# A change to a kernel

A Trainium2 kernel in raw Bass. Each change is traced through the code before it is run; then its result is given, and at the end why.

## The inputs

From the reference program:

~~~python
kernel_name = 'mk_cond_resid_d2_seqx_r8_08b205'
~~~

The reference program's inputs, by name, type and shape:

~~~text
x: float32 [128, 32, 256]
cond_2048: float32 [128, 256]
L0_cond_W_emb: float32 [256, 512]
L0_cond_b_emb: float32 [512]
L0_cond_g_norm: float32 [256]
L0_cond_W_qkv: float32 [256, 768]
L0_cond_g_q: float32 [16]
L0_cond_g_k: float32 [16]
L0_cond_W_out: float32 [256, 256]
L1_cond_W_ih: float32 [256, 768]
L1_cond_W_hh: float32 [256, 768]
L1_cond_b_ih: float32 [768]
L1_cond_b_hh: float32 [768]
~~~

## The kernel

This version passes the check below. Parts that the changes do not touch are left out, as marked.

~~~python
from contextlib import ExitStack
import concourse.bass as bass
from concourse import mybir
F32 = mybir.dt.float32
F32R = mybir.dt.float32r
ALU = mybir.AluOpType
ACT = mybir.ActivationFunctionType
AX_X = mybir.AxisListType.X
P = 128
B, T, D = 128, 32, 256
HEADS, DH = 16, 16
KC = D // P
GB = P // T
NG = B // GB
HC = HEADS // KC
# ... lines 16 to 24 stand in the diff
    ctx = ExitStack()
    with ctx:
        def sb(name, shape, dt=F32):
            return ctx.enter_context(nc.sbuf_tensor(name, shape, dt))
        def bank(name):
            return ctx.enter_context(nc.psum_tensor(name, [P, BANK], F32))
        def sem(name):
            return ctx.enter_context(nc.semaphore(name))
        ident = sb("ident", [P, P])
# ... lines 34 to 37 left out
        wqkv_hi = sb("wqkv_hi", [P, KC, 3 * D], F32R)
        wqkv_lo = sb("wqkv_lo", [P, KC, 3 * D], F32R)
# ... lines 40 to 57 left out
        x_in = sb("x_in", [P, NG, D])
        square_x = sb("square_x", [P, D])
        xhat = sb("xhat", [P, 2, D])
        xmod = sb("xmod", [P, 2, D])
        xn = sb("xn", [P, 2, D])
        xn_hi = sb("xn_hi", [P, 2, D], F32R)
        xn_lo = sb("xn_lo", [P, 2, D], F32R)
# ... lines 65 to 71 stand in the diff
        newton_b = sb("newton_b", [P, 2, NS])
        rs = sb("rs", [P, 2, NS])
        qkn = sb("qkn", [P, 2, 2 * D])
        kT = sb("kT", [P, 2, D])
        qT = sb("qT", [P, 4, D])
        k_diag = sb("k_diag", [P, 2, KC * GB, HC, T])
        v_diag = sb("v_diag", [P, 4, GB, HEADS, VW])
        row_max = sb("row_max", [P, 2, HEADS])
        logits = sb("logits", [P, 2, HEADS * T])
        probs = sb("probs", [P, 2, HEADS * T])
        probsT = sb("probsT", [P, 2, HEADS, T])
        inv_sum = sb("inv_sum", [P, 2, HEADS])
        o_sb = sb("o_sb", [P, 2, D])
        oT = sb("oT", [P, 2, D])
        oT_hi = sb("oT_hi", [P, 2, D], F32R)
        oT_lo = sb("oT_lo", [P, 2, D], F32R)
        x2 = sb("x2", [P, 2, D])
        x2T = sb("x2T", [P, KC * T * B])
# ... lines 90 to 100 left out
            sizes = {k: v for k, v in zip("abc", shape)}
            return flat.rearrange(f"p ({names}) -> p {names}", **sizes)
        r_g, z_g, omz, rh, npre, n_g, zh, zn = (gru_tile(KC, B) for _ in range(8))
# ... lines 104 to 110 stand in the diff
        vec_loaded = sem("vec_loaded")
        qkv_loaded = sem("qkv_loaded")
        wo_loaded = sem("wo_loaded")
# ... lines 114 to 129 left out
        wo_hi_ready = sem("wo_hi_ready")
        wo_ready = sem("wo_ready")
        wih_hi_ready = sem("wih_hi_ready")
# ... lines 133 to 141 stand in the diff
        rs_ready = sem("rs_ready")
        xhat_ready = sem("xhat_ready")
        xT_ps = sem("xT_ps")
        xmod_ready = sem("xmod_ready")
        xn_ready = sem("xn_ready")
        xn_hi_ready = sem("xn_hi_ready")
        xn_lo_ready = sem("xn_lo_ready")
        qk_ps = sem("qk_ps")
        v_ps = sem("v_ps")
        sq_ready = sem("sq_ready")
        qkn_ready = sem("qkn_ready")
        v_ready = sem("v_ready")
        qkT_ps = sem("qkT_ps")
        kT_ready = sem("kT_ready")
        qT_ready = sem("qT_ready")
        k_diag_ready = [sem("k_diag_ready0"), sem("k_diag_ready1")]
        s_ps = sem("s_ps")
        max_ready = sem("max_ready")
        logits_ready = sem("logits_ready")
        probs_ready = sem("probs_ready")
        probsT_ready = sem("probsT_ready")
        o_ps = sem("o_ps")
        inv_ready = sem("inv_ready")
        o_ready = sem("o_ready")
        oT_ready = sem("oT_ready")
        oT_hi_ready = sem("oT_hi_ready")
        oT_lo_ready = sem("oT_lo_ready")
        w_ps = sem("w_ps")
        x2_ready = sem("x2_ready")
        x2T_ps = sem("x2T_ps")
        x2T_ready = sem("x2T_ready")
# ... lines 173 to 185 left out
        y_ps = sem("y_ps")
        y_ready = sem("y_ready")
        out_done = [sem("out_done0"), sem("out_done1")]
        def group(base, u, lag, count=NG):
            g = base + (u - lag)
            if isinstance(g, int) and not 0 <= g < count:
                return None
            return g
        def later(g, n):
            return not isinstance(g, int) or g >= n
        def spread(g, slot):
            return (g - slot) * (8 * HC) + 16 * HC
        def pipeline(eng, body, last):
            for i in range(FIRST_LOOPED):
                body(i - i % UNROLL, i % UNROLL)
            with eng.Fori(FIRST_LOOPED // UNROLL, NG // UNROLL) as q:
                for u in range(UNROLL):
                    body(q * UNROLL, u)
            for i in range(NG, last + 1):
# ... lines 205 to 211 stand in the diff
        def pair_index(base, n):
            return (base // 4) * 2 + n if isinstance(base, int) else turn[0] * 2 + n
        def has_pair(base, n):
            return not isinstance(base, int) or base // 2 + n < T // 2
        def x2T_pair(u):
            return x2T[:, :].rearrange("p (c u n) -> p c u n", c=KC, n=2 * B)[:, :, u, :]
        turn = [0]
        def gru_steps(eng, body):
# ... lines 220 to 227 left out
        R_COL, Z_COL, IN_COL, HN_COL, SPARE_COL = 0, 2 * B, 0, 2 * B, 3 * B
        block = ctx.enter_context(nc.Block())
        @block.sync
        def _(sp):
# ... lines 232 to 237 left out
            sp.dma_start(stage_w[:, :, :], w_qkv.rearrange("(c p) n -> p c n", p=P)).then_inc(qkv_loaded, 16)
            load_x(1)
            sp.dma_start(stage_wo[:, :, :], w_out.rearrange("(c p) n -> p c n", p=P)).then_inc(wo_loaded, 16)
            load_x(2)
            sp.dma_start(w_hh_sb[:, :, :], w_hh.rearrange("(c p) n -> p c n", p=P)).then_inc(hh_loaded, 16)
            for i in range(3, len(x_loaded)):
                load_x(i)
            sp.wait_ge(wqkv_ready, 1)
# ... lines 246 to 260 stand in the diff
                    sp.wait_ge(x2T_ready, NG)
                    sp.dma_start(out[:, :, :].rearrange("b (u e) d -> b u (e d)", e=2)[:, q * 2 + slot, :],
                                 y_out[:, slot, :, :].rearrange("p e d -> p (e d)")).then_inc(out_done[slot], 16)
            for slot in range(2):
                sp.wait_ge(out_done[slot], 16 * (T // 4))
        @block.gpsimd
        def _(pool):
            pool.memset(ident[:, :], 0.0).then_inc(ident_zero, 1)
# ... lines 269 to 274 stand in the diff
                pool.wait_ge(wih_hi_ready, 1)
                pool.tensor_tensor(wih_lo[:, :, :], stage_w[:, :, :], wih_hi[:, :, :].bitcast(F32),
                                   ALU.subtract).then_inc(wih_ready, 1)
            def body(base, u):
                g = group(base, u, LAG_MOD)
                if g is not None:
                    slot = (u - LAG_MOD) % 2
                    shift = mod_shift[:, :, g, :].unsqueeze(3).broadcast_to([P, KC, GB, T])
                    pool.wait_ge(xmod_ready, g + 1)
                    if later(g, 2):
                        pool.wait_ge(xn_lo_ready, g - 1)
# ... lines 286 to 310 stand in the diff
                pool.tensor_tensor(pair_lo[:, slot, :, :], x2T_pair(u), pair_hi[:, slot, :, :].bitcast(F32),
                                   ALU.subtract).then_inc(pair_lo_ready, 1)
            split_pair(0, 0)
            split_pair(1, 1)
            def step(base, s):
                t = base + s
                for c in range(KC):
# ... lines 318 to 325 stand in the diff
                    pool.wait_ge(y_ps, t - 1)
# ... lines 327 to 332 stand in the diff
            act.dma_start(w_emb_sb[:, :, :], w_emb.rearrange("(c p) n -> p c n", p=P)).then_inc(emb_loaded, 16)
            for row, vector in ((0, b_ih), (6, b_hh), (12, b_emb), (16, g_norm)):
                n = vector.shape[0] // P
                act.dma_start(vec_rows[row:row + n, :], vector.rearrange("(n p) -> n p", p=P)).then_inc(vec_loaded, 16)
            for row, gain in ((18, g_q), (19, g_k)):
                act.dma_start(vec_rows[row:row + 1, :].rearrange("o (h d) -> o h d", d=DH),
                              gain.unsqueeze(0).unsqueeze(0).broadcast_to([1, HC, DH])).then_inc(vec_loaded, 16)
            act.preload_act_table_set("natural_log_exp_and_others")
            act.wait_ge(vec_ps, 1)
            act.copy(vec_cols[:, :], p_o[:, 0:20]).then_inc(vec_cols_ready, 1)
            act.wait_ge(condT_ps, 1)
            act.copy(h[:, 1, :, :], p_w[:, 0:KC * B].rearrange("p (c b) -> p c b", c=KC)).then_inc(condT_ready, 1)
# ... lines 345 to 350 stand in the diff
                    if isinstance(n, int):
# ... lines 352 to 361 stand in the diff
                if g is not None:
                    slot = (u - LAG_PV) % 2
                    act.wait_ge(logits_ready, g + 1)
# ... lines 365 to 448 stand in the diff
            def split_pair(u, slot):
                act.copy(pair_hi[:, slot, :, :], x2T_pair(u)).then_inc(pair_hi_ready, 1)
            split_pair(0, 0)
            split_pair(1, 1)
            def step(base, s):
                t = base + s
                pair_slot, e = s // 2, s % 2
                for c in range(KC):
# ... lines 457 to 463 left out
                    act.activation(omz[:, c, :], z_in, ACT.Sigmoid, bias=bneg[:, KC + c:KC + c + 1],
                                   scale=-1.0).then_inc(omz_ready[c], 1)
# ... lines 466 to 485 stand in the diff
            dve.memset(v_diag[:, :, :, :, :], 0.0).then_inc(diag_clear, 1)
            dve.wait_ge(diag_clear, 1)
            for b in range(GB):
                last = dve.memset(v_diag[T * b:T * b + T, :, b, :, DH:VW], 1.0)
            last.then_inc(ones_ready, 1)
            dve.wait_ge(vec_cols_ready, 1)
            dve.scalar_tensor_tensor(out=gqk[:, :], in0=gq_col, scalar=DH ** -0.5, in1=gk_col,
                                     op0=ALU.mult, op1=ALU.mult).then_inc(vec_ready, 1)
            dve.tensor_scalar(bemb1[:, :], bemb[:, 0:KC], 1.0, None, ALU.add).then_inc(vec_ready, 1)
# ... lines 495 to 508 left out
            def output_weights():
                dve.wait_ge(wo_loaded, 16)
                dve.wait_ge(ident_ready, 1)
                for c in range(KC):
                    last = dve.tensor_tensor(stage_wo[:, c, c * P:c * P + P], stage_wo[:, c, c * P:c * P + P],
                                             ident[:, :], ALU.add)
                last.then_inc(wo_sum, 1)
# ... lines 516 to 518 left out
                dve.tensor_tensor(wo_lo[:, :, :], stage_wo[:, :, :], wo_hi[:, :, :].bitcast(F32),
                                  ALU.subtract).then_inc(wo_ready, 1)
            def gru_biases():
                dve.tensor_tensor(bsum[:, :], bih[:, 0:2 * KC], bhh[:, 0:2 * KC], ALU.add).then_inc(gru_bias, 1)
# ... lines 523 to 545 stand in the diff
                    dve.wait_ge(xT_ps, g + 1)
# ... lines 547 to 620 stand in the diff
                for c in range(KC):
                    xnh = gru_bank(pair_slot, c, 1)
                    dve.wait_ge(r_ready[c], t + 1)
                    dve.scalar_tensor_tensor(out=rh[:, c, :], in0=xnh[:, HN_COL:HN_COL + B],
                                             scalar=bhh[:, 2 * KC + c:2 * KC + c + 1], in1=r_g[:, c, :],
                                             op0=ALU.add, op1=ALU.mult).then_inc(rh_ready[c], 1)
# ... lines 627 to 632 stand in the diff
                    dve.wait_ge(zh_ready[c], t + 1)
                    if later(t, 2):
# ... lines 635 to 640 stand in the diff
                terms = [(a[c], w[c]) for c in range(KC) for a, w in ((hi, whi), (hi, wlo), (lo, whi))]
                for i, (a, w) in enumerate(terms):
                    last = pe.matmul(dst, a, w, start=start and i == 0, stop=i == len(terms) - 1,
                                     skip_group_check=True)
                return last
            pe.wait_ge(ident_ready, 1)
            pe.wait_ge(vec_loaded, 16 * 6)
            pe.transpose(p_o[:, 0:20], vec_rows[:, :], ident[0:20, 0:20]).then_inc(vec_ps, 1)
            pe.wait_ge(cond_loaded, 16)
            for c in range(KC):
                last = pe.transpose(p_w[:, c * B:c * B + B], cond_sb[:, c * P:c * P + P], ident[:, :])
            last.then_inc(condT_ps, 1)
            pe.wait_ge(condT_ready, 1)
            pe.wait_ge(emb_loaded, 16)
            for m in range(2 * KC):
                for c in range(KC):
# ... lines 657 to 696 stand in the diff
                        .then_inc(w_ps, 1)
                g = group(base, u, LAG_PV)
                if g is not None:
                    pe.wait_ge(probsT_ready, g + 1)
                    pe.wait_ge(v_ready, g + 1)
                    if later(g, 1):
                        pe.wait_ge(o_ready, g)
                    for hq in range(HEADS // 4):
                        for j in range(4):
                            c, e = hq // 2, hq % 2
                            head = HC * c + 2 * j + e
                            dst = p_o[32 * j:32 * j + 32, 0:GB * HEADS // 4 * VW]\
                                .rearrange("p (b n f) -> p b n f", b=GB, f=VW)[:, :, hq, :]
# ... lines 710 to 748 stand in the diff
            def input_gates(slot, c, part):
                xhi = [pair_hi[:, slot, k, :] for k in range(KC)]
                xlo = [pair_lo[:, slot, k, :] for k in range(KC)]
                for name, col in ((("r", R_COL), ("z", Z_COL)), (("n", IN_COL),))[part]:
                    whi, wlo = gate(wih_hi, name, c), gate(wih_lo, name, c)
                    dst = gru_bank(slot, c, part)[:, col:col + 2 * B]
                    products(dst, whi, wlo, xhi, xlo, start=name != "z")
            def state_gates(s, c, k):
# ... lines 757 to 759 left out
                for name, dst in (("z", rz[:, Z_COL + e * B:Z_COL + e * B + B]), ("n", xnh[:, HN_COL:HN_COL + B]),
                                  ("r", rz[:, R_COL + e * B:R_COL + e * B + B])):
                    last = pe.matmul(dst, gate(w_hh_sb, name, c)[k], moving, start=name == "n" and k == 0,
# ... lines 763 to 820 left out
~~~

## The check

Each version is built for the chip and then run in the instruction-level simulator with its race detector on. The run must end, and the outputs must be finite and agree with the reference within bounds. A version can fail by a data race, a semaphore race, a deadlock, NaN or inf, wrong values, a read of memory that it has not written, or a refusal by the build. The simulator fills memory that was never written with NaN and refuses most reads of bytes that still belong to an earlier tile.

## Change 1, to the kernel above

~~~diff
--- before.py
+++ after.py
@@ -16,9 +16,16 @@
 BANK = 512
 VW = DH + 1
 RMS_EPS = 1e-6
-LAG_X, LAG_MOD, LAG_QKV, LAG_S, LAG_PV, LAG_OUT = 0, 1, 2, 4, 5, 6
+LAG_X = 0
+LAG_MOD = 1
+LAG_QK = 2
+LAG_V = LAG_QKT = 3
+LAG_S = 5
+LAG_PV = 6
+LAG_OUT = 7
+LAG_X2T = 8
 UNROLL = 4
-FIRST_LOOPED = 8
+FIRST_LOOPED = 12
 def adaptive_attention_gru(
     nc: bass.Bass, x, cond, w_emb, b_emb, g_norm, w_qkv, g_q, g_k, w_out, w_ih, w_hh, b_ih, b_hh, out,
 ):
@@ -65,7 +72,8 @@
         NS = 2 * HEADS + 1
         square_qk = sb("square_qk", [P, 2 * D])
         ss = sb("ss", [P, 2, NS])
-        ms = sb("ms", [P, 2, NS])
+        ms4 = sb("ms4", [P, 2, NS])
+        threes = sb("threes", [P, NS])
         ln_ms = sb("ln_ms", [P, 2, NS])
         rs0 = sb("rs0", [P, 2, NS])
         newton_a = sb("newton_a", [P, 2, NS])
@@ -104,7 +112,9 @@
         yT = gru_tile(2, KC, B)
         y_out = gru_tile(2, 2, D)
         banks = [bank(f"bank{i}") for i in range(8)]
-        p_xT, p_qk, p_v, p_qkT, p_s, p_o, p_w, p_x2T = banks
+        p_T, p_v, p_qkT, p_s, p_o, p_w = banks[0:6]
+        p_qk = banks[6:8]
+        p_xT, p_x2T = p_T[:, 0:D], p_T[:, D:2 * D]
         x_loaded = [sem(f"x_loaded{i}") for i in range(8)]
         cond_loaded = sem("cond_loaded")
         emb_loaded = sem("emb_loaded")
@@ -133,9 +143,10 @@
         wih_ready = sem("wih_ready")
         gru_bias = sem("gru_bias")
         gru_bias_ready = sem("gru_bias_ready")
+        threes_ready = sem("threes_ready")
         ssx_ready = sem("ssx_ready")
         ssqk_ready = sem("ssqk_ready")
-        ms_ready = sem("ms_ready")
+        ms4_ready = sem("ms4_ready")
         ln_ready = sem("ln_ready")
         rs0_ready = sem("rs0_ready")
         newton_step = sem("newton_step")
@@ -205,7 +216,7 @@
                 body(i - i % UNROLL, i % UNROLL)
         def norm_columns(n):
             if isinstance(n, int):
-                return (0 if n >= LAG_QKV else NS - 1), (NS if n < NG else NS - 1)
+                return (0 if n >= LAG_QK else NS - 1), (NS if n < NG else NS - 1)
             return 0, NS
         def gru_bank(pair_slot, chunk, part):
             return banks[4 * pair_slot + 2 * chunk + part]
@@ -246,15 +257,15 @@
             sp.dma_start(stage_w[:, :, :], w_ih.rearrange("(c p) n -> p c n", p=P)).then_inc(ih_loaded, 16)
             sp.wait_ge(ones_ready, 1)
             def body(base, u):
-                g = group(base, u, LAG_QKV)
-                if g is not None:
-                    slot = (u - LAG_QKV) % 2
+                g = group(base, u, LAG_QKT)
+                if g is not None:
+                    slot = (u - LAG_QKT) % 2
                     sp.wait_ge(kT_ready, g + 1)
                     for hd in range(HC):
                         rows = slice(DH * hd, DH * hd + DH)
                         sp.dma_start(k_diag[rows, slot, :, hd, :],
                                      kT[rows, slot, :].rearrange("p (j k) -> p j k", k=T)).then_inc(k_diag_ready[slot], 16)
-            pipeline(sp, body, NG - 1 + LAG_QKV)
+            pipeline(sp, body, NG - 1 + LAG_QKT)
             with sp.Fori(0, T // 4) as q:
                 for slot in range(2):
                     sp.wait_ge(y_ready, q * 4 + 2 * slot + 2)
@@ -269,6 +280,7 @@
             pool.wait_ge(ident_zero, 1)
             pool.affine_select(out=ident[:, :], in_=ident[:, :], compare_op=ALU.not_equal, fill=1.0, base=0,
                                pattern=[[-1, P]], channel_multiplier=1).then_inc(ident_ready, 1)
+            LATE_WEIGHTS = NG
             def split_late_weights():
                 pool.wait_ge(ih_loaded, 16)
                 pool.tensor_copy(wih_hi[:, :, :], stage_w[:, :, :]).then_inc(wih_hi_ready, 1)
@@ -286,25 +298,46 @@
                     pool.tensor_tensor(xn[:, slot, :].rearrange("p (c b t) -> p c b t", c=KC, b=GB),
                                        xmod[:, slot, :].rearrange("p (c b t) -> p c b t", c=KC, b=GB),
                                        shift, ALU.add).then_inc(xn_ready, 1)
-                    pool.wait_ge(xn_hi_ready, g + 1)
-                    if later(g, 2):
-                        pool.wait_ge(v_ps, g - 1)
-                    pool.tensor_tensor(xn_lo[:, slot, :], xn[:, slot, :], xn_hi[:, slot, :].bitcast(F32),
-                                       ALU.subtract).then_inc(xn_lo_ready, 1)
-                g = group(base, u, LAG_PV)
-                if g is not None:
-                    slot = (u - LAG_PV) % 2
-                    pool.wait_ge(oT_hi_ready, g + 1)
-                    if later(g, 2):
-                        pool.wait_ge(w_ps, g - 1)
+                o = group(base, u, LAG_OUT)
+                if o is not None:
+                    slot = (u - LAG_OUT) % 2
+                    pool.wait_ge(oT_hi_ready, o + 1)
+                    if later(o, 2):
+                        pool.wait_ge(w_ps, o - 1)
                     pool.tensor_tensor(oT_lo[:, slot, :].rearrange("p (c b t) -> p b c t", c=KC, b=GB),
                                        oT[:, slot, :].rearrange("p (b c t) -> p b c t", c=KC, b=GB),
                                        oT_hi[:, slot, :].bitcast(F32).rearrange("p (c b t) -> p b c t", c=KC, b=GB),
                                        ALU.subtract).then_inc(oT_lo_ready, 1)
-                if isinstance(base, int) and base + u == LAG_QKV:
+                if g is not None:
+                    slot = (u - LAG_MOD) % 2
+                    pool.wait_ge(xn_hi_ready, g + 1)
+                    if later(g, 2):
+                        pool.wait_ge(v_ps, g - 1)
+                    pool.tensor_tensor(xn_lo[:, slot, :], xn[:, slot, :], xn_hi[:, slot, :].bitcast(F32),
+                                       ALU.subtract).then_inc(xn_lo_ready, 1)
+                n = group(base, u, LAG_X, NG + LAG_QK)
+                if n is not None:
+                    nslot = u % 2
+                    lo, hi = norm_columns(n)
+                    y0, a, b = rs0[:, nslot, lo:hi], newton_a[:, nslot, lo:hi], newton_b[:, nslot, lo:hi]
+                    pool.wait_ge(rs0_ready, n + 1)
+                    pool.tensor_tensor(a, y0, y0, ALU.mult).then_inc(newton_step, 1)
+                    pool.wait_ge(newton_step, 3 * n + 1)
+                    pool.tensor_tensor(b, a, ms4[:, nslot, lo:hi], ALU.mult).then_inc(newton_step, 1)
+                    pool.wait_ge(newton_step, 3 * n + 2)
+                    pool.tensor_tensor(a, threes[:, lo:hi], b, ALU.subtract).then_inc(newton_step, 1)
+                    pool.wait_ge(newton_step, 3 * n + 3)
+                    if later(n, 2):
+                        pool.wait_ge(xhat_ready, min(n - 1, NG) if isinstance(n, int) else n - 1)
+                        if later(n, 2 + LAG_QK):
+                            pool.wait_ge(qkn_ready, n - 1 - LAG_QK)
+                    pool.tensor_tensor(rs[:, nslot, lo:hi], a, y0, ALU.mult).then_inc(rs_ready, 1)
+                if isinstance(base, int) and base + u == LATE_WEIGHTS:
                     split_late_weights()
+            pool.memset(threes[:, :], 3.0).then_inc(threes_ready, 1)
+            pool.wait_ge(threes_ready, 1)
             pool.wait_ge(mod_ready, 1)
-            pipeline(pool, body, NG - 1 + LAG_PV)
+            pipeline(pool, body, NG - 1 + LAG_OUT)
             pool.wait_ge(x2T_ready, NG)
             def split_pair(u, slot):
                 pool.wait_ge(pair_hi_ready, u + 1)
@@ -318,8 +351,6 @@
                     pool.wait_ge(z_ready[c], t + 1)
                     pool.tensor_tensor(zh[:, c, :], z_g[:, c, :], h[:, (s + 1) % 2, c, :],
                                        ALU.mult).then_inc(zh_ready[c], 1)
-                if s % 2 == 1 and has_pair(base, s // 2 + 2):
-                    split_pair(pair_index(base, s // 2 + 2), s // 2)
                 pool.wait_ge(h_ready[0], t + 1)
                 pool.wait_ge(h_ready[1], t + 1)
                 if later(t, 2):
@@ -327,6 +358,8 @@
                 pool.tensor_tensor(yT[:, s % 2, :, :], h[:, s % 2, :, :],
                                    x2T[:, :].rearrange("p (c t b) -> p c t b", c=KC, b=B)[:, :, t, :],
                                    ALU.add).then_inc(yT_ready, 1)
+                if s % 2 == 0 and has_pair(base, s // 2 + 2):
+                    split_pair(pair_index(base, s // 2 + 2), s // 2)
             gru_steps(pool, step)
         @block.scalar
         def _(act):
@@ -345,6 +378,11 @@
             act.wait_ge(qkv_loaded, 16)
             act.copy(wqkv_hi[:, :, :], stage_w[:, :, :]).then_inc(wqkv_hi_ready, 1)
             def body(base, u):
+                m = group(base, u, LAG_MOD)
+                if m is not None:
+                    act.wait_ge(rs_ready, m + 1)
+                    if later(m, 2):
+                        act.wait_ge(xT_ps, m - 1)
                 n = group(base, u, LAG_X)
                 nslot = u % 2
                 if n is not None:
@@ -352,10 +390,10 @@
                         if n % 4 == 0:
                             act.wait_ge(x_loaded[n // 4], 16)
                         if n == FIRST_LOOPED - 1:
-                            for loaded in x_loaded[2:]:
+                            for loaded in x_loaded[FIRST_LOOPED // 4:]:
                                 act.wait_ge(loaded, 16)
                     if later(n, 2):
-                        act.wait_ge(ms_ready, n - 1)
+                        act.wait_ge(ms4_ready, n - 1)
                     if later(n, 1):
                         act.wait_ge(ssx_ready, n)
                 g = group(base, u, LAG_PV)
@@ -365,84 +403,79 @@
                     if later(g, 2):
                         act.wait_ge(probsT_ready, g - 1)
                     act.activation(probs[:, slot, :], logits[:, slot, :], ACT.Exp).then_inc(probs_ready, 1)
+                if m is not None:
+                    mslot = (u - LAG_MOD) % 2
+                    act.activation(xhat[:, mslot, :], x_in[:, m, :], ACT.Copy,
+                                   scale=rs[:, mslot, NS - 1:NS]).then_inc(xhat_ready, 1)
                 if n is not None:
                     act.activation(square_x[:, :], x_in[:, n, :], ACT.Square, scale=(DH / D) ** 0.5,
                                    accum_out=ss[:, nslot, NS - 1:NS]).then_inc(ssx_ready, 1)
-                g = group(base, u, LAG_QKV)
+                g = group(base, u, LAG_QK)
                 if g is not None:
                     act.wait_ge(qk_ps, g + 1)
                     if later(g, 1):
                         act.wait_ge(ssqk_ready, g)
-                    act.activation(square_qk[:, :], p_qk[:, :], ACT.Square).then_inc(sq_ready, 1)
+                    act.activation(square_qk[:, :], p_qk[(u - LAG_QK) % 2][:, :], ACT.Square).then_inc(sq_ready, 1)
+                d = group(base, u, LAG_X2T)
+                if d is not None:
+                    act.wait_ge(x2T_ps, d + 1)
+                g = group(base, u, LAG_OUT)
+                if g is not None:
+                    slot = (u - LAG_OUT) % 2
+                    act.wait_ge(oT_ready, g + 1)
+                    if later(g, 2):
+                        act.wait_ge(w_ps, g - 1)
+                    act.copy(oT_hi[:, slot, :].rearrange("p (c b t) -> p b c t", c=KC, b=GB),
+                             oT[:, slot, :].rearrange("p (b c t) -> p b c t", c=KC, b=GB))\
+                       .then_inc(oT_hi_ready, 1)
+                if d is not None:
+                    act.copy(x2T[:, :].rearrange("p (c t g b) -> p c t g b", c=KC, t=T, b=GB)[:, :, :, d, :],
+                             p_x2T.rearrange("p (c b t) -> p c t b", c=KC, b=GB)).then_inc(x2T_ready, 1)
                 def values(sequences):
                     for b in sequences:
                         rows = slice(T * b, T * b + T)
-                        last = act.copy(v_diag[rows, (u - LAG_QKV) % 4, b, :, 0:DH],
+                        last = act.copy(v_diag[rows, (u - LAG_V) % 4, b, :, 0:DH],
                                         p_v[rows, 0:D].rearrange("p (h d) -> p h d", h=HEADS))
                     return last
-                if g is not None:
-                    act.wait_ge(v_ps, g + 1)
-                    if later(g, 4):
-                        act.wait_ge(o_ps, g - 3)
-                    if isinstance(g, int) and g == 0:
+                v = group(base, u, LAG_V)
+                if v is not None:
+                    act.wait_ge(v_ps, v + 1)
+                    if later(v, 4):
+                        act.wait_ge(o_ps, v - 3)
+                    if isinstance(v, int) and v == 0:
                         act.wait_ge(ones_ready, 2)
                     values(range(0, 2))
-                n = group(base, u, LAG_X, NG + LAG_QKV)
+                if m is not None:
+                    slot = (u - LAG_MOD) % 2
+                    act.wait_ge(xn_ready, m + 1)
+                    if later(m, 2):
+                        act.wait_ge(v_ps, m - 1)
+                    act.copy(xn_hi[:, slot, :], xn[:, slot, :]).then_inc(xn_hi_ready, 1)
+                n = group(base, u, LAG_X, NG + LAG_QK)
                 if n is not None:
                     lo, hi = norm_columns(n)
-                    act.wait_ge(ms_ready, n + 1)
-                    act.activation(ln_ms[:, nslot, lo:hi], ms[:, nslot, lo:hi], ACT.Ln).then_inc(ln_ready, 1)
+                    act.wait_ge(ms4_ready, n + 1)
+                    act.activation(ln_ms[:, nslot, lo:hi], ms4[:, nslot, lo:hi], ACT.Ln).then_inc(ln_ready, 1)
                     act.wait_ge(ln_ready, n + 1)
                     if later(n, 2):
                         act.wait_ge(rs_ready, n - 1)
                     act.activation(rs0[:, nslot, lo:hi], ln_ms[:, nslot, lo:hi], ACT.Exp,
                                    scale=-0.5).then_inc(rs0_ready, 1)
-                if g is not None:
+                if v is not None:
                     values(range(2, GB)).then_inc(v_ready, 1)
-                n = group(base, u, LAG_X)
-                if n is not None:
-                    act.wait_ge(rs_ready, n + 1)
-                    if later(n, 2):
-                        act.wait_ge(xT_ps, n - 1)
-                g = group(base, u, LAG_MOD)
-                if g is not None:
-                    slot = (u - LAG_MOD) % 2
-                    if later(g, 2):
-                        act.wait_ge(v_ps, g - 1)
-                    act.wait_ge(xn_ready, g + 1)
-                    act.copy(xn_hi[:, slot, :], xn[:, slot, :]).then_inc(xn_hi_ready, 1)
-                if n is not None:
-                    act.activation(xhat[:, nslot, :], x_in[:, n, :], ACT.Copy,
-                                   scale=rs[:, nslot, NS - 1:NS]).then_inc(xhat_ready, 1)
-                g = group(base, u, LAG_QKV)
-                if g is not None:
-                    slot = (u - LAG_QKV) % 2
+                g = group(base, u, LAG_QKT)
+                if g is not None:
+                    slot = (u - LAG_QKT) % 2
                     act.wait_ge(qkT_ps, g + 1)
                     if later(g, 2):
                         act.wait_ge(k_diag_ready[slot], spread(g - 2, slot))
-                    act.copy(kT[:, (u - LAG_QKV) % 2, :], p_qkT[:, D:2 * D]).then_inc(kT_ready, 1)
+                    act.copy(kT[:, slot, :], p_qkT[:, D:2 * D]).then_inc(kT_ready, 1)
                     if later(g, 4):
                         act.wait_ge(s_ps, g - 3)
-                d = group(base, u, LAG_OUT)
-                if d is not None:
-                    act.wait_ge(x2T_ps, d + 1)
-                if g is not None:
-                    act.activation(qT[:, (u - LAG_QKV) % 4, :], p_qkT[:, 0:D], ACT.Copy,
+                    act.activation(qT[:, (u - LAG_QKT) % 4, :], p_qkT[:, 0:D], ACT.Copy,
                                    scale=gqk[:, 0:1]).then_inc(qT_ready, 1)
-                if d is not None:
-                    act.copy(x2T[:, :].rearrange("p (c t g b) -> p c t g b", c=KC, t=T, b=GB)[:, :, :, d, :],
-                             p_x2T[:, 0:D].rearrange("p (c b t) -> p c t b", c=KC, b=GB)).then_inc(x2T_ready, 1)
-                g = group(base, u, LAG_PV)
-                if g is not None:
-                    slot = (u - LAG_PV) % 2
-                    act.wait_ge(oT_ready, g + 1)
-                    if later(g, 2):
-                        act.wait_ge(w_ps, g - 1)
-                    act.copy(oT_hi[:, slot, :].rearrange("p (c b t) -> p b c t", c=KC, b=GB),
-                             oT[:, slot, :].rearrange("p (b c t) -> p b c t", c=KC, b=GB))\
-                       .then_inc(oT_hi_ready, 1)
             act.wait_ge(vec_ready, 1)
-            pipeline(act, body, NG - 1 + LAG_OUT)
+            pipeline(act, body, NG - 1 + LAG_X2T)
             act.preload_act_table(ACT.Sigmoid)
             act.wait_ge(gru_bias_ready, 1)
             act.wait_ge(x2T_ready, NG)
@@ -466,20 +499,9 @@
                     act.wait_ge(npre_ready[c], t + 1)
                     act.activation(n_g[:, c, :], npre[:, c, :], ACT.Tanh,
                                    bias=bih[:, 2 * KC + c:2 * KC + c + 1]).then_inc(n_ready[c], 1)
-                    if c == 0 and s % 2 == 1 and has_pair(base, s // 2 + 2):
-                        split_pair(pair_index(base, s // 2 + 2), s // 2)
-                if later(t, 1):
-                    store_step(t - 1, (s - 1) % 4, 1 - pair_slot)
-            def store_step(t, s, pair_slot):
-                act.wait_ge(y_ps, t + 1)
-                if s % 2 == 0 and later(t, 4):
-                    act.wait_ge(out_done[s // 2], (t - s) * 4)
-                for c in range(KC):
-                    last = act.copy(y_out[:, s // 2, s % 2, c * P:c * P + P],
-                                    gru_bank(pair_slot, c, 1)[:, SPARE_COL:SPARE_COL + P])
-                last.then_inc(y_ready, 1)
+                if e == 0 and has_pair(base, s // 2 + 2):
+                    split_pair(pair_index(base, s // 2 + 2), s // 2)
             gru_steps(act, step)
-            store_step(T - 1, 3, 0)
         @block.vector
         def _(dve):
             dve.memset(k_diag[:, :, :, :, :], 0.0).then_inc(ones_ready, 1)
@@ -523,23 +545,30 @@
                 dve.wait_ge(gru_bias, 1)
                 dve.tensor_scalar(bneg[:, :], bsum[:, :], -1.0, None, ALU.mult).then_inc(gru_bias_ready, 1)
             def body(base, u):
+                o = group(base, u, LAG_OUT)
+                if o is not None:
+                    slot = (u - LAG_OUT) % 2
+                    o_heads = p_o[:, 0:GB * HEADS // 4 * VW].rearrange("p (n f) -> p n f", f=VW)
+                    dve.wait_ge(o_ps, o + 1)
+                    dve.reciprocal(inv_sum[:, slot, :], o_heads[:, :, DH]).then_inc(inv_ready, 1)
+                    dve.wait_ge(inv_ready, o + 1)
+                    dve.tensor_tensor(o_sb[:, slot, :].rearrange("p (n d) -> p n d", d=DH), o_heads[:, :, 0:DH],
+                                      inv_sum[:, slot, :].unsqueeze(2).broadcast_to([P, HEADS, DH]),
+                                      ALU.mult).then_inc(o_ready, 1)
                 g = group(base, u, LAG_PV)
                 if g is not None:
                     slot = (u - LAG_PV) % 2
-                    s_heads = p_s[:, :].rearrange("p (h k) -> p h k", h=HEADS)
-                    dve.wait_ge(s_ps, g + 1)
-                    dve.tensor_reduce(row_max[:, slot, :], s_heads, AX_X, ALU.max).then_inc(max_ready, 1)
-                    dve.wait_ge(max_ready, g + 1)
-                    if later(g, 2):
-                        dve.wait_ge(probs_ready, g - 1)
-                    dve.tensor_tensor(logits[:, slot, :].rearrange("p (h k) -> p h k", h=HEADS), s_heads,
-                                      row_max[:, slot, :].unsqueeze(2).broadcast_to([P, HEADS, T]),
-                                      ALU.subtract).then_inc(logits_ready, 1)
                     dve.wait_ge(probs_ready, g + 1)
                     if later(g, 2):
                         dve.wait_ge(o_ps, g - 1)
                     dve.transpose(probsT[:, slot, :, :].rearrange("p h q -> p (h q)"), probs[:, slot, :])\
                        .then_inc(probsT_ready, 1)
+                if o is not None:
+                    slot = (u - LAG_OUT) % 2
+                    dve.wait_ge(o_ready, o + 1)
+                    if later(o, 2):
+                        dve.wait_ge(oT_lo_ready, o - 1)
+                    dve.transpose(oT[:, slot, :], o_sb[:, slot, :]).then_inc(oT_ready, 1)
                 g = group(base, u, LAG_MOD)
                 if g is not None:
                     slot = (u - LAG_MOD) % 2
@@ -547,74 +576,70 @@
                     if later(g, 2):
                         dve.wait_ge(xn_ready, g - 1)
                     dve.tensor_tensor(xmod[:, slot, :].rearrange("p (c b t) -> p c b t", c=KC, b=GB),
-                                      p_xT[:, 0:D].rearrange("p (c b t) -> p c b t", c=KC, b=GB),
+                                      p_xT.rearrange("p (c b t) -> p c b t", c=KC, b=GB),
                                       mod_scale[:, :, g, :].unsqueeze(3).broadcast_to([P, KC, GB, T]),
                                       ALU.mult).then_inc(xmod_ready, 1)
-                g = group(base, u, LAG_QKV)
+                g = group(base, u, LAG_QKT)
+                if g is not None:
+                    slot = (u - LAG_QKT) % 2
+                    dve.wait_ge(rs_ready, g + LAG_QK + 1)
+                    if later(g, 2):
+                        dve.wait_ge(qkT_ps, g - 1)
+                    dve.tensor_tensor(qkn[:, slot, :].rearrange("p (h d) -> p h d", d=DH),
+                                      p_qk[slot][:, :].rearrange("p (h d) -> p h d", d=DH),
+                                      rs[:, (u - 1) % 2, 0:2 * HEADS].unsqueeze(2).broadcast_to([P, 2 * HEADS, DH]),
+                                      ALU.mult).then_inc(qkn_ready, 1)
+                g = group(base, u, LAG_QK)
                 nslot = u % 2
                 if g is not None:
                     dve.wait_ge(sq_ready, g + 1)
                     dve.tensor_reduce(ss[:, nslot, 0:2 * HEADS],
                                       square_qk[:, :].rearrange("p (h d) -> p h d", d=DH),
                                       AX_X, ALU.add).then_inc(ssqk_ready, 1)
-                n = group(base, u, LAG_X, NG + LAG_QKV)
+                n = group(base, u, LAG_X, NG + LAG_QK)
                 if n is not None:
                     lo, hi = norm_columns(n)
                     if g is not None:
                         dve.wait_ge(ssqk_ready, g + 1)
                     if lo < NS - 1 < hi or g is None:
                         dve.wait_ge(ssx_ready, n + 1)
-                    dve.tensor_scalar(ms[:, nslot, lo:hi], ss[:, nslot, lo:hi], 1.0 / DH, RMS_EPS,
-                                      ALU.mult, ALU.add).then_inc(ms_ready, 1)
-                d = group(base, u, LAG_OUT)
-                if d is not None:
+                    if later(n, 2):
+                        dve.wait_ge(rs_ready, n - 1)
+                    dve.tensor_scalar(ms4[:, nslot, lo:hi], ss[:, nslot, lo:hi], 4.0 / DH, 4.0 * RMS_EPS,
+                                      ALU.mult, ALU.add).then_inc(ms4_ready, 1)
+                g = group(base, u, LAG_S)
+                s_heads = p_s[:, :].rearrange("p (h k) -> p h k", h=HEADS)
+                if g is not None:
+                    slot = (u - LAG_S) % 2
+                    dve.wait_ge(s_ps, g + 1)
+                    dve.tensor_reduce(row_max[:, slot, :], s_heads, AX_X, ALU.max).then_inc(max_ready, 1)
+                if o is not None:
                     slot = (u - LAG_OUT) % 2
-                    dve.wait_ge(w_ps, d + 1)
-                    if later(d, 2):
-                        dve.wait_ge(x2T_ps, d - 1)
-                    dve.tensor_tensor(x2[:, slot, :], p_w[:, 0:D], x_in[:, d, :], ALU.add).then_inc(x2_ready, 1)
-                if n is not None:
-                    y0, a, b = rs0[:, nslot, lo:hi], newton_a[:, nslot, lo:hi], newton_b[:, nslot, lo:hi]
-                    dve.wait_ge(rs0_ready, n + 1)
-                    dve.scalar_tensor_tensor(out=a, in0=y0, scalar=-0.5, in1=y0, op0=ALU.mult,
-                                             op1=ALU.mult).then_inc(newton_step, 1)
-                    dve.wait_ge(newton_step, 2 * n + 1)
-                    dve.tensor_tensor(b, a, ms[:, nslot, lo:hi], ALU.mult).then_inc(newton_step, 1)
-                    dve.wait_ge(newton_step, 2 * n + 2)
-                    if later(n, 2) and n_has_x(n - 2):
-                        dve.wait_ge(xhat_ready, n - 1)
-                    dve.scalar_tensor_tensor(out=rs[:, nslot, lo:hi], in0=b, scalar=1.5, in1=y0, op0=ALU.add,
-                                             op1=ALU.mult).then_inc(rs_ready, 1)
-                if g is not None:
-                    slot = (u - LAG_QKV) % 2
-                    dve.wait_ge(rs_ready, n + 1)
-                    if later(g, 2):
-                        dve.wait_ge(qkT_ps, g - 1)
-                    dve.tensor_tensor(qkn[:, slot, :].rearrange("p (h d) -> p h d", d=DH),
-                                      p_qk[:, :].rearrange("p (h d) -> p h d", d=DH),
-                                      rs[:, nslot, 0:2 * HEADS].unsqueeze(2).broadcast_to([P, 2 * HEADS, DH]),
-                                      ALU.mult).then_inc(qkn_ready, 1)
-                g = group(base, u, LAG_PV)
-                if g is not None:
-                    slot = (u - LAG_PV) % 2
-                    o_heads = p_o[:, 0:GB * HEADS // 4 * VW].rearrange("p (n f) -> p n f", f=VW)
-                    dve.wait_ge(o_ps, g + 1)
-                    dve.reciprocal(inv_sum[:, slot, :], o_heads[:, :, DH]).then_inc(inv_ready, 1)
-                    dve.wait_ge(inv_ready, g + 1)
-                    dve.tensor_tensor(o_sb[:, slot, :].rearrange("p (n d) -> p n d", d=DH), o_heads[:, :, 0:DH],
-                                      inv_sum[:, slot, :].unsqueeze(2).broadcast_to([P, HEADS, DH]),
-                                      ALU.mult).then_inc(o_ready, 1)
-                    dve.wait_ge(o_ready, g + 1)
-                    if later(g, 2):
-                        dve.wait_ge(oT_lo_ready, g - 1)
-                    dve.transpose(oT[:, slot, :], o_sb[:, slot, :]).then_inc(oT_ready, 1)
-                if isinstance(base, int) and base + u == LAG_QKV:
+                    dve.wait_ge(w_ps, o + 1)
+                    if later(o, 2):
+                        dve.wait_ge(x2T_ps, o - 1)
+                    dve.tensor_tensor(x2[:, slot, :], p_w[:, 0:D], x_in[:, o, :], ALU.add).then_inc(x2_ready, 1)
+                if g is not None:
+                    slot = (u - LAG_S) % 2
+                    dve.wait_ge(max_ready, g + 1)
+                    if later(g, 2):
+                        dve.wait_ge(probs_ready, g - 1)
+                    dve.tensor_tensor(logits[:, slot, :].rearrange("p (h k) -> p h k", h=HEADS), s_heads,
+                                      row_max[:, slot, :].unsqueeze(2).broadcast_to([P, HEADS, T]),
+                                      ALU.subtract).then_inc(logits_ready, 1)
+                if isinstance(base, int) and base + u == LAG_QK:
                     output_weights()
-                if isinstance(base, int) and base + u == LAG_QKV + 1:
+                if isinstance(base, int) and base + u == LAG_QK + 1:
                     gru_biases()
-            def n_has_x(n):
-                return not isinstance(n, int) or n < NG
             pipeline(dve, body, NG - 1 + LAG_OUT)
+            def store_step(t, s, pair_slot):
+                dve.wait_ge(y_ps, t + 1)
+                if s % 2 == 0 and later(t, 4):
+                    dve.wait_ge(out_done[s // 2], (t - s) * 4)
+                for c in range(KC):
+                    last = dve.tensor_copy(y_out[:, s // 2, s % 2, c * P:c * P + P],
+                                    gru_bank(pair_slot, c, 1)[:, SPARE_COL:SPARE_COL + P])
+                last.then_inc(y_ready, 1)
             def step(base, s):
                 t = base + s
                 pair_slot, e = s // 2, s % 2
@@ -627,6 +652,8 @@
                     dve.wait_ge(rh_ready[c], t + 1)
                     dve.tensor_tensor(npre[:, c, :], xnh[:, IN_COL + e * B:IN_COL + e * B + B], rh[:, c, :],
                                       ALU.add).then_inc(npre_ready[c], 1)
+                    if c == KC - 1 and later(t, 1):
+                        store_step(t - 1, (s - 1) % 4, 1 - pair_slot)
                     dve.wait_ge(n_ready[c], t + 1)
                     dve.tensor_tensor(zn[:, c, :], omz[:, c, :], n_g[:, c, :], ALU.mult).then_inc(zn_ready[c], 1)
                     dve.wait_ge(zn_ready[c], t + 1)
@@ -635,6 +662,7 @@
                         dve.wait_ge(yT_ready, t - 1)
                     dve.tensor_tensor(h[:, s % 2, c, :], zn[:, c, :], zh[:, c, :], ALU.add).then_inc(h_ready[c], 1)
             gru_steps(dve, step)
+            store_step(T - 1, 3, 0)
         @block.tensor
         def _(pe):
             def products(dst, hi, lo, whi, wlo, start=True):
@@ -657,40 +685,83 @@
                     last = pe.matmul(p_s[:, m * B:m * B + B], w_emb_sb[:, c, m * P:m * P + P], h[:, 1, c, :],
                                      start=c == 0, stop=c == KC - 1)
             last.then_inc(emb_ps, 1)
+            def projection_input(u, lag):
+                slot = (u - lag) % 2
+                return ([xn_hi[:, slot, c * P:c * P + P] for c in range(KC)],
+                        [xn_lo[:, slot, c * P:c * P + P] for c in range(KC)])
             def body(base, u):
-                g = group(base, u, LAG_QKV)
-                if g is not None:
-                    slot = (u - LAG_QKV) % 2
-                    hi = [xn_hi[:, slot, c * P:c * P + P] for c in range(KC)]
-                    lo = [xn_lo[:, slot, c * P:c * P + P] for c in range(KC)]
+                g = group(base, u, LAG_QK)
+                if g is not None:
                     pe.wait_ge(xn_lo_ready, g + 1)
                     if isinstance(g, int) and g == 0:
                         pe.wait_ge(wqkv_ready, 1)
-                    if later(g, 1):
-                        pe.wait_ge(qkn_ready, g)
-                    products(p_qk[:, :], hi, lo, [wqkv_hi[:, c, 0:2 * D] for c in range(KC)],
+                    if later(g, 2):
+                        pe.wait_ge(qkn_ready, g - 1)
+                    hi, lo = projection_input(u, LAG_QK)
+                    products(p_qk[(u - LAG_QK) % 2][:, :], hi, lo, [wqkv_hi[:, c, 0:2 * D] for c in range(KC)],
                              [wqkv_lo[:, c, 0:2 * D] for c in range(KC)]).then_inc(qk_ps, 1)
+                g = group(base, u, LAG_MOD)
+                d = group(base, u, LAG_X2T)
+                if g is not None or d is not None:
+                    if isinstance(base, int):
+                        i = base + u
+                        if i > LAG_MOD:
+                            pe.wait_ge(xmod_ready, min(i - LAG_MOD, NG))
+                        if i > LAG_X2T:
+                            pe.wait_ge(x2T_ready, i - LAG_X2T)
+                    else:
+                        pe.wait_ge(xmod_ready, g)
+                        pe.wait_ge(x2T_ready, d)
+                if g is not None:
+                    pe.wait_ge(xhat_ready, g + 1)
+                    for c in range(KC):
+                        last = pe.transpose(p_xT[:, c * P:c * P + P], xhat[:, (u - LAG_MOD) % 2, c * P:c * P + P],
+                                            ident[:, :])
+                    last.then_inc(xT_ps, 1)
+                if d is not None:
+                    pe.wait_ge(x2_ready, d + 1)
+                    for c in range(KC):
+                        last = pe.transpose(p_x2T[:, c * P:c * P + P], x2[:, (u - LAG_X2T) % 2, c * P:c * P + P],
+                                            ident[:, :])
+                    last.then_inc(x2T_ps, 1)
+                g = group(base, u, LAG_V)
+                if g is not None:
                     if later(g, 1):
                         pe.wait_ge(v_ready, g)
+                    hi, lo = projection_input(u, LAG_V)
                     products(p_v[:, 0:D], hi, lo, [wqkv_hi[:, c, 2 * D:3 * D] for c in range(KC)],
                              [wqkv_lo[:, c, 2 * D:3 * D] for c in range(KC)]).then_inc(v_ps, 1)
-                g = group(base, u, LAG_MOD)
-                if g is not None:
-                    slot = (u - LAG_MOD) % 2
-                    pe.wait_ge(xhat_ready, g + 1)
+                g = group(base, u, LAG_S)
+                if g is not None:
+                    slot = (u - LAG_S) % 2
+                    pe.wait_ge(k_diag_ready[slot], spread(g, slot))
+                    pe.wait_ge(qT_ready, g + 1)
                     if later(g, 1):
-                        pe.wait_ge(xmod_ready, g)
+                        pe.wait_ge(logits_ready, g)
                     for c in range(KC):
-                        last = pe.transpose(p_xT[:, c * P:c * P + P], xhat[:, slot, c * P:c * P + P], ident[:, :])
-                    last.then_inc(xT_ps, 1)
-                d = group(base, u, LAG_OUT)
-                if d is not None:
+                        for b in range(GB):
+                            last = pe.matmul(p_s[T * b:T * b + T, c * D:c * D + D],
+                                             qT[:, (u - LAG_S) % 4, c * P + T * b:c * P + T * b + T],
+                                             k_diag[:, slot, GB * c + b, :, :].rearrange("p h k -> p (h k)"),
+                                             start=True, stop=True)
+                    last.then_inc(s_ps, 1)
+                g = group(base, u, LAG_QKT)
+                if g is not None:
+                    slot = (u - LAG_QKT) % 2
+                    pe.wait_ge(qkn_ready, g + 1)
+                    if later(g, 1):
+                        pe.wait_ge(qT_ready, g)
+                    for m in range(2 * KC):
+                        last = pe.transpose(p_qkT[:, m * P:m * P + P], qkn[:, slot, m * P:m * P + P], ident[:, :])
+                    last.then_inc(qkT_ps, 1)
+                g = group(base, u, LAG_OUT)
+                if g is not None:
                     slot = (u - LAG_OUT) % 2
-                    pe.wait_ge(oT_lo_ready, d + 1)
-                    if isinstance(d, int) and d == 0:
+                    pe.wait_ge(oT_lo_ready, g + 1)
+                    if isinstance(g, int) and g == 0:
                         pe.wait_ge(wo_ready, 1)
-                    if later(d, 1):
-                        pe.wait_ge(x2_ready, d)
+                    if later(g, 1):
+                        pe.wait_ge(x2_ready, g)
                     products(p_w[:, 0:D], [oT_hi[:, slot, c * P:c * P + P] for c in range(KC)],
                              [oT_lo[:, slot, c * P:c * P + P] for c in range(KC)],
                              [wo_hi[:, c, :] for c in range(KC)], [wo_lo[:, c, :] for c in range(KC)])\
@@ -710,39 +781,8 @@
                             last = pe.matmul(dst, probsT[:, (u - LAG_PV) % 2, head, :],
                                              v_diag[:, (u - LAG_PV) % 4, :, head, :], start=True, stop=True)
                     last.then_inc(o_ps, 1)
-                g = group(base, u, LAG_S)
-                if g is not None:
-                    slot = (u - LAG_S) % 2
-                    pe.wait_ge(k_diag_ready[slot], spread(g, slot))
-                    pe.wait_ge(qT_ready, g + 1)
-                    if later(g, 1):
-                        pe.wait_ge(logits_ready, g)
-                    for c in range(KC):
-                        for b in range(GB):
-                            last = pe.matmul(p_s[T * b:T * b + T, c * D:c * D + D],
-                                             qT[:, (u - LAG_S) % 4, c * P + T * b:c * P + T * b + T],
-                                             k_diag[:, (u - LAG_S) % 2, GB * c + b, :, :].rearrange("p h k -> p (h k)"),
-                                             start=True, stop=True)
-                    last.then_inc(s_ps, 1)
-                g = group(base, u, LAG_QKV)
-                if g is not None:
-                    slot = (u - LAG_QKV) % 2
-                    pe.wait_ge(qkn_ready, g + 1)
-                    if later(g, 1):
-                        pe.wait_ge(qT_ready, g)
-                    for m in range(2 * KC):
-                        last = pe.transpose(p_qkT[:, m * P:m * P + P], qkn[:, slot, m * P:m * P + P], ident[:, :])
-                    last.then_inc(qkT_ps, 1)
-                if d is not None:
-                    slot = (u - LAG_OUT) % 2
-                    pe.wait_ge(x2_ready, d + 1)
-                    if later(d, 1):
-                        pe.wait_ge(x2T_ready, d)
-                    for c in range(KC):
-                        last = pe.transpose(p_x2T[:, c * P:c * P + P], x2[:, slot, c * P:c * P + P], ident[:, :])
-                    last.then_inc(x2T_ps, 1)
             pe.wait_ge(mod_ready, 1)
-            pipeline(pe, body, NG - 1 + LAG_OUT)
+            pipeline(pe, body, NG - 1 + LAG_X2T)
             def gate(weights, name, c):
                 col = "rzn".index(name) * D + c * P
                 return [weights[:, k, col:col + P] for k in range(KC)]
~~~

### Trace

1. Hunks in order.
- Lags: QK 2, V and QKT 3, S 5, PV 6, OUT 7, X2T 8; `FIRST_LOOPED` 12.
- `ms` becomes `ms4`; new `threes`.
- Banks: `p_T`=0, `p_v`=1, `p_qkT`=2, `p_s`=3, `p_o`=4, `p_w`=5, `p_qk`=6,7; `p_xT` and `p_x2T` are halves of bank 0.
- Semaphores `threes_ready`, `ms4_ready`.
- `norm_columns` uses `LAG_QK`.
- SP: `k_diag` spread at `LAG_QKT`.
- Pool: `split_late_weights` at iteration 32; Newton step moved here; `oT_lo` at `LAG_OUT`.
- Pool GRU: `split_pair` moves to even steps, after `yT`.
- ACT: body reordered; `x_loaded[3:]`; `split_pair` at `e == 0`; `store_step` removed.
- DVE: body reordered; `store_step` added.
- PE: body reordered; `p_qk` double-buffered.

2. Loop range. `Fori(3, 8)` covers i = 12..31; the smallest group there is 12-8 = 4, so every dynamic `later` wait has a valid value. ACT waits `x_loaded[0..2]` at n = 0, 4, 8 and the rest at n = 11. All loads are covered.

3. Newton arithmetic. `ms4` = 4ms, so y0 = r/2 with r = ms^-0.5. Then (3 - y0²·4ms)·y0 = (3-1)·r/2 = r. For a general estimate y = 2·y0 it is y(1.5 - 0.5·y²·ms), the old step. Three increments per n match `3 * n + 1..3`. All operands are SBUF, legal for GpSimd. `threes` is written and waited on before the pipeline. The third instruction overwrites `a` after `newton_step >= 3n+2` shows its reader complete.

4. `rs` slots. Slot n%2 holds x statistics of group n and qk statistics of group n-2. ACT `xhat` for m reads slot m%2 after `rs_ready >= m+1`. DVE `qkn` for g at i = g+3 reads slot (u-1)%2 = g%2 after `rs_ready >= g+3`; for g = 31 that is 34, and n runs 0..33. The overwrite waits `xhat_ready >= n-1` (capped at 32) and `qkn_ready >= n-3`, the readers of n-2. `ms4` overwrite waits `rs_ready >= n-1`, which also follows ACT's Ln of n-2. `ss` column writes by DVE for n follow, on ACT's chain, `sq_ready`, issued after `ms4_ready >= n-1`; at n = 32, 33 that ACT wait is absent, but ACT waited `ms4_ready >= n` at iteration n-1. Closed.

5. Bank 0, shared. Does PE write while others read? At iteration i PE waits `xmod_ready >= i-1` and `x2T_ready >= i-8`, which are all reads of earlier iterations. But within iteration i: PE transposes into `p_xT`, increments `xT_ps`, then waits `x2_ready >= d+1` and transposes into `p_x2T`. DVE waits only `dve.wait_ge(xT_ps, g + 1)` and `xn_ready`, then reads `p_xT`. First case i = 8: g = 7, d = 0. DVE's earlier waits in iteration 8 are `o_ps >= 2`, `inv_ready >= 2`, `probs_ready >= 3`, `o_ps >= 1`, `o_ready >= 2`; `x2T_ps >= o-1` comes later in the body and only for o ≥ 2. `o_ps >= 2` is PE iteration 7. Nothing orders DVE's read of columns 0..255 against PE's write of columns 256..511 of bank 0, all partitions. DVE's read starts from completion of the `p_xT` transposes; PE's write only follows them in its own queue, behind `x2_ready >= d+1`.

6. ACT against DVE on bank 0. ACT waits `x2T_ps >= d+1` and reads `p_x2T`. Its preceding waits at i = 8 include `qk_ps >= 7`, `ssqk_ready >= 6` (DVE iteration 7), `oT_ready >= 2` (DVE iteration 8, placed before `xmod`), `logits_ready >= 3` (iteration 7). The wait `xn_ready >= m+1`, which follows `xmod`, stands after the `x2T` copy. So ACT's read and DVE's `xmod` read of bank 0 are unordered too. The Trainium skill, page "PSUM — Partial Sum Buffer", states that two engines on one bank and quadrant collide even at disjoint columns, reads against reads included, and that guarding must go by bank and not by address. Steps 5 and 6 are both bank conflicts, repeated for i = 8..32.

7. `p_qk`. PE writes slot g%2 after `qkn_ready >= g-1`; that `qkn` followed `rs_ready`, hence ACT's Square of g-2. ACT's Square of g precedes `qkn` of g through the same chain. `xn_hi`/`xn_lo` slot overwrite waits `v_ps >= g-1`: group g-2 V runs at PE iteration g+1, the same iteration as the writer, and PE reaches it after QK of g-1 and the transposes, which need `xhat` of g, issued earlier on ACT. No cycle.

8. Cycle test for one iteration i. DVE begins on `o_ps` from PE i-1; `probs` from ACT i needs `logits` of DVE i-1 and `rs_ready >= i` from Pool i-1. PE QK needs `xn_lo` of Pool i-1. PE V waits `v_ready >= g` from ACT i-1. PE S for g = i-5 needs `k_diag` and `qT` from i-2. PE QKT needs DVE `qkn` of i, which waits `rs_ready >= i`. PE OUT needs Pool `oT_lo` of i, which follows Pool `xn` (DVE `xmod`, PE transpose) and ACT `oT_hi`. ACT `oT_hi` follows `x2T_ps`, needing `x2` of DVE i-1. PE PV waits `probsT` and `o_ready >= g`, both at the head of DVE i. DVE `ms4` needs ACT Square, already issued. The chain resolves.

9. `k_diag` and `v_diag`. SP overwrites slot g%2 after `kT_ready >= g+1` (ACT iteration g+3). The reader of g-2 is PE S at iteration g+3, placed before QKT, and `kT` waits `qkT_ps >= g+1`. Matmuls complete in program order per the Trainium skill page "TensorE: Matmul & The Clock Gate", so this closes. `v_diag` waits `o_ps >= v-3`: group v-4 PV at iteration v+2, one before. `o_sb` overwrite for o follows DVE's wait on `oT_lo_ready >= o-2` at o-1; the transpose of o-2 is covered through `w_ps >= o-1`, waited at iteration o-2.

10. Late weights. `base + u == 32` lies in the unrolled tail 32..38, so it runs once, after `ih_loaded`. PE's wait on `wih_ready` is in left-out lines.

11. GRU. `split_pair` at even t overwrites `pair_hi` slot s//2 for pair u+2. ACT has waited `npre_ready[c] >= t+1`, whose bank inputs come from that slot's `input_gates`; Pool waits `pair_hi_ready`. The PE's waits for these (lines 763 to 820) are left out. DVE `store_step(t-1)` waits `y_ps >= t`, needing Pool `yT` of t-1, which needs only `h_ready` of t-1. The bank choice `1 - pair_slot` is carried over; whether PE touches that bank at the new point rests on left-out lines.

12. Weighing. Values, counts and liveness hold on the printed lines. The finding is bank 0: from iteration 8, PE's `p_x2T` write and ACT's `p_x2T` read have no semaphore path to DVE's `p_xT` read. The missing order is structural on every schedule. The bytes are disjoint, so a pass is possible only if the detector sees no conflict there; a PSUM bank conflict is expected first.

Verdict before the run: it fails with a data race (chance of passing: 22 in 100).

### Result

The version failed with a data race.

~~~text
PsumBankConflict: PSUM bank conflict (core 0): DVE READ(bank0) and the earlier PE WRITE(bank0) both use PSUM bank 0, partitions 0-31, and nothing orders them: the earlier instruction is PE instruction #183 and engine DVE is only synchronized with PE instructions through #181.
Prior Instruction I-2846 :  PE Matmult out=[dt.float32@bank0_set+384:[[512, 128], [1, 128]]] in=[dt.float32@ident_set:[[128, 128], [1, 128]], dt.float32@x2_set+128:[[512, 128], [1, 128]]] start_tensor_calc=True stop_tensor_calc=True is_transpose=True tile_size=(128, 128) tile_position=(0, 0)  update:S[x2T_ps]++1
Current Instruction I-1859 : DVE TensorTensor wait:S[xn_ready]>=6 out=[dt.float32@xmod_set+256:[[512, 128], [1, 256]]] in=[dt.float32@bank0_set:[[512, 128], [1, 256]], dt.float32@mod_scale_set+28:[[256, 128], [128, 2], [1, 4], [0, 32]]] op=AluOpType.mult  update:S[xmod_ready]++1
~~~

## Trying a fix

Step 5, with step 6, found this: DVE's `p_xT` read waiting `xn_ready>=6` (g = 7) and PE #183 writing from `x2` are unordered on bank 0. The second transpose must wait for the same iteration's `xmod_ready`; ACT's later read then follows through `x2T_ps`.

~~~diff
--- before.py
+++ after.py
@@ -720,4 +720,6 @@
                     last.then_inc(xT_ps, 1)
                 if d is not None:
+                    if g is not None:
+                        pe.wait_ge(xmod_ready, g + 1)
                     pe.wait_ge(x2_ready, d + 1)
                     for c in range(KC):
~~~

PE now writes `p_x2T` only after DVE's bank 0 read, and ACT reads after PE. The guard covers the tail, where `g` is None and the earlier wait already counts to NG. The new wait cannot close a cycle: `xmod` needs the `p_xT` transposes, ACT's `probs` and earlier iterations, none of which needs this `p_x2T` write. The main risk is a second fault in the GRU, where `store_step` now runs on DVE beside left-out PE lines. Chance of passing: 82 in 100.

The patched version passed the check.

The pass confirms that `xmod_ready >= g + 1`, placed before the `x2` transposes, cures the reported conflict; the patched version was not run on a chip. Step 6's conflict is closed by the code, since ACT's read waits `x2T_ps`, though no run tested it alone. The two `p_T` halves stay in one bank. PE gives up running those transposes, and what it issues after them, beside the same iteration's `xmod`.

## Why change 1 failed

The rule that decides comes from the Trainium skill, page "PSUM — Partial Sum Buffer": two engines must be kept apart by bank and quadrant, even where their columns are disjoint. Before the change `p_xT` and `p_x2T` each had a bank of its own, so DVE's `xmod` needed no order against PE's `x2` transposes or ACT's `x2T` copy.

On a chip, by that page, an overlap raises `PSUM_COLLISION` and corrupts the reads (not run).

The trace in hindsight. Step 5 decided it: pair, bank, g = 7 and d = 0 match the message. Step 6's conflict holds in the code of the failing version, but no run reported it; the patched version orders it too.

Step 9, "waited at iteration o-2": that wait belongs to group o-2, iteration o+5; the ordering holds.

Step 11, "needs only `h_ready` of t-1": Pool's step t-1 also waits `z_ready` and, from t-1 = 2, `y_ps >= t-2`.

Steps 10 and 11 rested on left-out PE lines; the patched version passed with them. The first result settles step 12's doubt: the detector reports disjoint columns of one bank.

To carry over. When a change packs two PSUM tensors into one bank on the same quadrants, list every engine that touches either half and check that each access is ordered against the other engines' writes and reads of the other half, within the same iteration as well as across iterations.
